# A change to a kernel

A Trainium2 kernel in raw Bass. Each change is traced through the code before it is run; then its result is given, and at the end why.

## The inputs

The reference program's inputs, by name, type and shape:

~~~text
x: float32 [32, 128, 128]
ctx_1024: float32 [32, 120, 128]
fside_BxSxS2_0: float32 [32, 128, 120]
mask_1x1xSxS2_bk0: bool [1, 1, 128, 120]
mask_BxS2_bf0: bool [32, 120]
g_xattn: float32 [2]
g_ffn: float32 [2]
L0_xattn_w_q: float32 [128, 128]
L0_xattn_w_k: float32 [128, 128]
L0_xattn_w_v: float32 [128, 128]
L0_xattn_w_o: float32 [128, 128]
L0_ffn_gate_w: float32 [64, 128]
L0_ffn_gate_b: float32 [64]
L0_ffn_w1: float32 [64, 88, 128]
L0_ffn_w2: float32 [64, 128, 88]
L0_ffn_w3: float32 [64, 88, 128]
L0_ffn_ws1: float32 [176, 128]
L0_ffn_ws2: float32 [128, 176]
L0_ffn_ws3: float32 [176, 128]
L1_xattn_in_proj_weight: float32 [384, 128]
L1_xattn_in_proj_bias: float32 [384]
L1_xattn_out_w: float32 [128, 128]
L1_xattn_out_b: float32 [128]
L1_xattn_head_scales: float32 [16]
L1_ffn_Wr: float32 [128, 8]
L1_ffn_W1: float32 [8, 128, 512]
L1_ffn_b1: float32 [8, 512]
L1_ffn_W2: float32 [8, 512, 128]
L1_ffn_b2: float32 [8, 128]
~~~

## The kernel

This version passes the check below. Parts that the changes do not touch are left out, as marked.

~~~python
from contextlib import ExitStack
import concourse.bass as bass
from concourse import mybir
F32 = mybir.dt.float32
BF16 = mybir.dt.bfloat16
F32R = mybir.dt.float32r
U32 = mybir.dt.uint32
I32 = mybir.dt.int32
U8 = mybir.dt.uint8
ALU = mybir.AluOpType
ACT = mybir.ActivationFunctionType
AX = mybir.AxisListType
B, S, D = 32, 128, 128
KV = 120
H, DK = 16, 8
G = 4
N = B * S
# ... lines 18 to 20 left out
K1 = N * 2 // E1
# ... lines 22 to 31 left out
class Steps:
    def __init__(self, eng, sem, per_batch, b, base=0):
        self.eng, self.sem, self.per_batch, self.b, self.k, self.base = eng, sem, per_batch, b, 0, base
    def then(self, instruction, apart=False):
        self.k += 1
        instruction.then_inc(self.sem, 1)
        value = self.b * self.per_batch + self.k + self.base
        if apart:
            Apart.wait(self.eng, self.sem, value)
        else:
            self.eng.wait_ge(self.sem, value)
    def note(self, instruction):
        self.k += 1
        instruction.then_inc(self.sem, 1)
    def settle(self, apart=False):
        value = self.b * self.per_batch + self.k + self.base
        if apart:
            Apart.wait(self.eng, self.sem, value)
        else:
            self.eng.wait_ge(self.sem, value)
    def end(self):
        assert self.k == self.per_batch, (self.k, self.per_batch)
class Chain(Steps):
    steps, made = None, 0
# ... lines 56 to 85 left out
def draining(i, ahead=0):
# ... lines 87 to 103 left out
def setup_block(nc, t, d, sem, ps):
# ... lines 105 to 110 left out
    first = [
# ... lines 112 to 123 left out
    with nc.Block() as block:
        @block.sync
        def _(sp):
            tile, src = tokens(0)
            sp.dma_start(tile, src).then_inc(loaded, 16)
            for tile, src in first:
                sp.dma_start(tile[:], src).then_inc(loaded, 16)
            sp.dma_start(t.ctx[:, 0, :], d.ctxT[0]).then_inc(t.ctx_loaded, 16)
            sp.sem_inc(Apart.set_up, 1)
            sp.wait_ge(loaded, n_first)
        @block.tensor
        def _(pe):
            pe.wait_ge(perm_made, 1)
            nc.tensor.matmul(ps[0][:, 0:2], t.perm[:], t.qkvb[:, 0:2], start=True, stop=True).then_inc(permuted, 1)
        @block.gpsimd
        def _(pool):
            c = Steps(pool, consts, 0, 0)
            select = lambda out, op, fill, base, pattern, cm: c.then(nc.gpsimd.affine_select(
                out=out, in_=out, compare_op=op, fill=fill, base=base, pattern=pattern, channel_multiplier=cm))
            for tile in (t.ident, t.identb):
                c.then(nc.gpsimd.memset(tile[:], 0.0))
                select(tile[:], ALU.not_equal, 1.0, 0, [[-1, 128]], 1)
            c.then(nc.gpsimd.memset(t.kmask4[:], 1.0))
            select(t.kmask4[:], ALU.is_ge, 0.0, 0, [[-DK, G], [-32, G]], 1)
            nc.gpsimd.affine_select(out=t.kmask4[:], in_=t.kmask4[:], compare_op=ALU.is_ge, fill=0.0, base=DK - 1,
                                    pattern=[[DK, G], [32, G]], channel_multiplier=-1).then_inc(consts_made, 1)
            c.then(nc.gpsimd.memset(t.minus_half[:], -0.5))
            nc.gpsimd.iota(t.iota_s[:], pattern=[[1, K1]], base=0, channel_multiplier=0).then_inc(numbered, 1)
            c.then(nc.gpsimd.memset(t.zeros[:], 0.0))
            t.consts_made = c.k
            t.value_bias_made, t.out_bias_made = 5, 11
        @block.scalar
        def _(act):
            act.wait_ge(numbered, 1)
            nc.scalar.activation(t.slotno[:], t.iota_s[:], ACT.Copy).then_inc(slots_made, 1)
            act.wait_ge(loaded, n_first)
            nc.scalar.activation(t.gate[:], t.graw[:], ACT.Tanh).then_inc(gates, 1)
            for q in range(1, 8):
                tile, src = tokens(q)
                act.dma_start(tile, src).then_inc(t.tokens_loaded, 16)
        @block.vector
        def _(dve):
            c = Chain(dve)
            c.then(nc.vector.memset(t.Vb[:], 0.0))
            c.then(nc.vector.memset(with_ones(t.Vb[:])[:, :, DK:DK + 1], 1.0))
            dve.wait_ge(loaded, n_first)
            c.then(nc.vector.tensor_scalar(t.mask0[:], t.mask_u8[:], NEG, -NEG, ALU.mult, ALU.add))
            c.then(nc.vector.tensor_copy(t.mask_f[:], t.mask_u8[:]))
            c.then(nc.vector.tensor_reduce(t.rowany[:], t.mask_f[:], AX.X, ALU.max))
            dve.wait_ge(consts_made, 1)
            c.then(nc.vector.tensor_reduce(t.kmask[:], t.kmask4[:], AX.X, ALU.add))
            c.then(nc.vector.tensor_copy(grouped(t.wqT[0][:]), by_group(t.wq_in[0][:])))
            c.then(nc.vector.tensor_copy(grouped(t.wkT[0][:]), by_group(t.wk_in[0][:])))
            nc.vector.tensor_copy(grouped(t.perm[:]), by_group(t.ident[:])).then_inc(perm_made, 1)
            dve.wait_ge(permuted, 1)
            c.then(nc.vector.tensor_copy(t.qkb[:], ps[0][:, 0:2]))
            c.then(nc.vector.tensor_scalar(t.qbs[:], t.qkb[:, 0:1], -DK ** -0.5, None, ALU.mult))
            dve.wait_ge(gates, 1)
            c.end()
def attention_block(nc, L, t, d, sem_, ps):
    def sem(name):
        return sem_(f"{name}_{L}")
# ... lines 186 to 200 left out
    ev.turned = sem("turned")
# ... lines 202 to 216 left out
    base = (lambda per_batch0: 0) if L == 0 else (lambda per_batch0: B * per_batch0)
# ... lines 218 to 237 left out
    M, PV, TB, SC = ps[0], ps[1], ps[2:4], ps[4:8]
# ... lines 239 to 245 left out
    def used(eng, event, value):
# ... lines 247 to 250 left out
    with nc.Block() as block:
        @block.sync
        def _(sp):
# ... lines 254 to 306 left out
        def _(pe):
# ... lines 308 to 337 left out
            def turn(b, r):
# ... lines 339 to 350 left out
                for j in range(G):
                    mm = nc.tensor.transpose(TB[r % 2][0:KV, S * j:S * j + S], t.P[:, r, j, :], t.ident[:])
                mm.then_inc(ev.turned, 1)
            def values(b, v, r):
# ... lines 355 to 365 left out
                for j in range(G):
                    mm = nc.tensor.matmul(pv_ps[32 * j:32 * j + 32, S * (r // 2):S * (r // 2) + S],
# ... lines 368 to 420 left out
        def _(act):
# ... lines 422 to 444 left out
            def keep_turned(b, r):
# ... lines 446 to 449 left out
                else:
                    Apart.wait(act, ev.turned, G * b + r + 1)
                    Apart.wait(act, ev.pv, G * (b - 1) + r + 1)
                    nc.scalar.activation(t.PT[0:KV, r, :], TB[r % 2][0:KV, :], ACT.Copy,
                                         scale=at_col(t.kept, b)).then_inc(ev.pt_act, 1)
            def copy_x(b, u):
                act.wait_ge(ev.xT, b + 1)
                used(act, ev.qkv, b - 1)
                nc.scalar.activation(t.xnT[:, u, :], xT_ps, ACT.Copy).then_inc(ev.xTc, 1)
            def copy_x2(b, u):
# ... lines 460 to 462 left out
                nc.scalar.activation(t.xT2[:, u, :], xT2_ps, ACT.Copy).then_inc(ev.xT2c, 1)
            def router_exp(b, u):
# ... lines 465 to 468 left out
                nc.scalar.activation(t.ex[:, u, 0:sc_w], lg_ps, ACT.Exp, bias=t.negmax[:, u, :],
                                     accum_out=t.exsum[:, u, :]).then_inc(ev.rexp, 1)
# ... lines 471 to 494 left out
        def _(pool):
            def rstd(b, u, k, stats, stepsem, v=None):
                Apart.wait(pool, stats, b + 1)
                queries0 = L == 0 and k == 0
                c = Steps(pool, stepsem, 4 if queries0 else 1 if k == 0 else 3, b, base(4 if k == 0 else 3))
# ... lines 500 to 516 left out
                nc.gpsimd.tensor_tensor(normed, normed, t.rstd[:, k, u, :].broadcast_to([128, D]), ALU.mult).then_inc(made, 1)
                c.end()
            def split_bias(m, u):
# ... lines 520 to 525 left out
                nc.gpsimd.tensor_tensor(t.bp[:, u, 1, :], t.fb2[:, 0, :], t.bp[:, u, 0, :],
                                        ALU.subtract).then_inc(ev.bias_parts, 1)
                c.end()
            def head_keys(n, w):
                pool.wait_ge(ev.k_kept, n + 1)
                used(pool, ev.scores, G * (n - 1))
                nc.gpsimd.tensor_tensor(t.Km[:, w, :, :], t.Kf[:, w, :].unsqueeze(1).broadcast_to([D, G, KV]),
                                        t.kmask[:].unsqueeze(2).broadcast_to([D, G, KV]),
                                        ALU.mult).then_inc(ev.k_heads, 1)
            def expert_sum(m, u):
# ... lines 536 to 541 left out
                nc.gpsimd.tensor_tensor(t.ysum[:, u, :], t.ysum[:, u, :], t.yrows[:, u, 2 * D:3 * D],
                                        ALU.add).then_inc(ev.ysum, 1)
                c.end()
            def add_out_bias(n):
                Apart.wait(pool, ev.xn, n + 1)
                nc.gpsimd.tensor_tensor(at(t.X, n), at(t.X, n), t.outbg[:], ALU.add).then_inc(ev.outb, 1)
            def keep_choice(p, u, v):
                pool.wait_ge(ev.sel, p + 1)
                nc.gpsimd.tensor_tensor(t.payload[:, v, D:D + E0], t.ex[:, u, :],
                                        t.exrec[:, u, :].broadcast_to([128, E0]), ALU.mult).then_inc(ev.shares, 1)
# ... lines 552 to 558 left out
            def select(out, op, fill, offset, pattern, cm):
                const.then(nc.gpsimd.affine_select(out=out, in_=out, compare_op=op, fill=fill, base=offset,
                                                   pattern=pattern, channel_multiplier=cm))
# ... lines 562 to 671 left out
        def _(dve):
# ... lines 673 to 684 left out
            def add_experts(m, u):
                Apart.wait(dve, ev.ysum, m + 1)
                ve.scalar_tensor_tensor(at(t.X, m), t.ysum[:, u, :], ffn_gate, at(t.X, m), ALU.mult,
                                        ALU.add).then_inc(ev.y_used, 1)
            def experts_added(m):
                Apart.wait(dve, ev.y_used, m + 1)
            def norm1(n, u, c):
# ... lines 692 to 694 left out
                ve.tensor_scalar(t.xn[:, u, :], at(t.X, n), t.mv[:, 0, u, 0:1], t.rstd[:, 0, u, :],
                                 ALU.subtract, ALU.mult).then_inc(ev.xn, 1)
# ... lines 697 to 699 left out
            def keep_turned(i, r):
                dve.wait_ge(ev.turned, G * i + r + 1)
# ... lines 702 to 704 left out
                else:
                    ve.tensor_scalar(t.PT[0:KV, r, :], TB[r % 2][0:KV, :], at_col(t.kept, i), None,
                                     ALU.mult).then_inc(ev.pt_dve, 1)
# ... lines 708 to 724 left out
            def residual(p, u):
# ... lines 726 to 731 left out
                ve.scalar_tensor_tensor(at(t.X, p), o_ps, attn_gate, at(t.X, p), ALU.mult,
                                        ALU.add).then_inc(ev.resid, 1)
# ... lines 734 to 756 left out
            def choose0(p, u, c):
                c.settle()
                used(dve, ev.sel_kept, p - 1)
                ve.tensor_tensor(t.sel[:, u, :], t.marked[:], t.biased[:], ALU.not_equal).then_inc(ev.sel, 1)
# ... lines 761 to 830 left out
            def step(i, k):
# ... lines 832 to 851 left out
                if isinstance(i, int) and i == 0:
                    first = Steps(dve, ev.v0, 1, 2, base(1))
# ... lines 854 to 889 left out
def experts0_block(nc, t, d, sem, ps):
# ... lines 891 to 911 left out
    CUM = ps[7], ps[5], ps[4], ps[6]
    FIRST = ps[3][:, 0:E0 // 4]
    Z, Y, TP, PICK = ps[4], ps[5], ps[6], ps[7]
# ... lines 915 to 925 left out
    def pair(n):
# ... lines 927 to 930 left out
    with nc.Block(no_gpsimd_drain=True) as block:
        @block.sync
        def _(sp):
            for g in range(NG):
                u = g % 2
                if g >= 2:
                    sp.wait_ge(r_h, g - 1)
                sp.dma_start(t.w13[:, u, :, :], d.w13T[:, GE * g:GE * g + GE, :]).then_inc(r_w[u], 16)
                if g >= 2:
                    sp.wait_ge(r_y, g - 1)
                sp.dma_start(t.w2[:, u, :, :], d.w2T[:, GE * g:GE * g + GE, :]).then_inc(r_w2[u], 16)
        @block.gpsimd
        def _(pool):
            def fetch(g):
                pool.wait_ge(l_tok, g + 1)
                if g >= 4:
                    pool.wait_ge(r_T, g - 3)
                    pool.wait_ge(l_row, g - 3)
                for k in range(4 * g, 4 * g + 4):
                    nc.gpsimd.indirect_dma_start(
                        out=t.xp[:, k % 16, :], out_offset=None, in_=d.rows0_flat,
                        in_offset=bass.IndirectOffsetOnAxis(ap=t.place_tok[:, k:k + 1], axis=0),
                        bounds_check=N - 1, oob_is_err=False).then_inc(fetched[g % 4], 16)
            def place(g):
                pool.wait_ge(r_yo, g + 1)
                pool.wait_ge(l_row, g + 1)
                if g >= 2:
                    pool.wait_ge(placed[g % 2], 64 * (g // 2))
                for k in range(4 * g, 4 * g + 4):
                    nc.gpsimd.indirect_dma_start(
                        out=d.choices_flat, out_offset=bass.IndirectOffsetOnAxis(ap=t.place_row[:, k:k + 1], axis=0),
                        in_=t.yo[:, g % 2, k % 4, :], in_offset=None,
                        bounds_check=N * K0 - 1, oob_is_err=False).then_inc(placed[g % 2], 16)
            fetch(0)
            fetch(1)
            for g in range(NG):
                if g + 2 < NG:
                    fetch(g + 2)
                place(g)
            for u in range(2):
                pool.wait_ge(placed[u], 64 * (NG // 2))
        @block.tensor
        def _(pe):
            def running_counts(j):
                for q in range(4 * j, 4 * j + 4):
                    mm = nc.tensor.matmul(CUM[j][:, 128 * (q % 4):128 * (q % 4) + 128],
                                          t.selall[:, 4 * q:4 * q + 4, :].rearrange("p e b -> p (e b)"), t.upto[:],
                                          start=True, stop=True)
                mm.then_inc(l_cum, 1)
            def picks(n):
# ... lines 981 to 985 left out
                for h in range(2):
                    q = (k + h) // 2
                    mm = nc.tensor.matmul(PICK[:, 129 * h:129 * h + 129],
                                          t.tile_of[:, q, 2 * h:2 * h + 2, :].rearrange("p e r -> p (e r)"),
                                          t.cumb[:, q, :], start=True, stop=True)
                mm.then_inc(l_pick, 1)
            def hidden(b, c):
# ... lines 993 to 995 left out
                for k, bank in enumerate(pair(n)):
                    mm = nc.tensor.matmul(bank[0:I0, :], t.ws13T[:, (2 * k + c) * I0:(2 * k + c + 1) * I0], rhs,
                                          start=True, stop=True)
                mm.then_inc(s_h, 1)
            def project(b):
# ... lines 1001 to 1005 left out
                for k in range(T4):
                    for c in range(2):
                        mm = nc.tensor.matmul(Z[:, D * k:D * k + D], t.uT[:, c, S * k:S * k + S],
                                              t.ws2T[:, c, :], start=(c == 0), stop=(c == 1))
                mm.then_inc(s_z, 1)
            def places(g):
# ... lines 1012 to 1016 left out
                for k in range(4):
                    mm = nc.tensor.transpose(TP[:, 128 * k:128 * k + 128], t.xp[:, 4 * (g % 4) + k, 0:D], t.ident[:])
                mm.then_inc(r_T, 1)
            def expert_hidden(g):
# ... lines 1021 to 1024 left out
                for e in range(GE):
                    for k, bank in enumerate(pair(n)):
                        mm = nc.tensor.matmul(bank[0:I0, CAP * e:CAP * e + CAP],
                                              t.w13[:, g % 2, e, k * I0:(k + 1) * I0],
                                              t.xpT[:, g % 2, CAP * e:CAP * e + CAP], start=True, stop=True)
                mm.then_inc(r_h, 1)
            def outputs(g):
# ... lines 1032 to 1035 left out
                for e in range(GE):
                    h = CAP * (e % 2)
                    mm = nc.tensor.matmul(Y[h:h + CAP, D * (e // 2):D * (e // 2) + D],
                                          t.gT[:, g % 2, CAP * e:CAP * e + CAP], t.w2[:, g % 2, e, :],
                                          start=True, stop=True)
                mm.then_inc(r_y, 1)
# ... lines 1042 to 1044 left out
            nc.tensor.matmul(FIRST, t.earlier[:], t.tile_count[:], start=True, stop=True).then_inc(l_first, 1)
# ... lines 1046 to 1071 left out
        @block.scalar
        def _(act):
            def silu(b, c):
                n = use(b, c)
                act.wait_ge(s_h, 2 * b + c + 1)
                free(act, n)
                nc.scalar.activation(t.silu[:, n % 2, :], pair(n)[0][0:I0, :], ACT.Silu).then_inc(s_e, 1)
            for b in range(AHEAD):
                silu(b, 0)
                silu(b, 1)
            for g in range(NG):
                act.wait_ge(r_T, g + 1)
                if g >= 2:
                    act.wait_ge(r_h, g - 1)
                nc.scalar.activation(t.xpT[:, g % 2, :], TP[:, :], ACT.Copy).then_inc(r_Tc, 1)
                n = last_uses[g]
                act.wait_ge(r_h, g + 1)
                free(act, n)
                nc.scalar.activation(t.silu[:, n % 2, :], pair(n)[0][0:I0, :], ACT.Silu).then_inc(r_e, 1)
                if g + AHEAD < NB:
                    silu(g + AHEAD, 0)
                    silu(g + AHEAD, 1)
        @block.vector
        def _(dve):
            ve = nc.vector
            c = Chain(dve)
            def gated(b, half):
# ... lines 1099 to 1102 left out
                ve.tensor_tensor(t.uT[:, half, :], pair(n)[1][0:I0, :], t.silu[:, n % 2, :], ALU.mult).then_inc(s_u, 1)
            def add_shared(b):
                dve.wait_ge(s_z, b + 1)
                rows = t.X[:, T4 * b:T4 * b + T4, :].rearrange("p k d -> p (k d)")
                ve.scalar_tensor_tensor(rows, Z[:, :], t.gate[:, 1:2], rows, ALU.mult, ALU.add).then_inc(s_zadd, 1)
# ... lines 1108 to 1112 left out
            def keep_counts(j):
                ve.tensor_tensor(t.cumb[:, 4 * j:4 * j + 4, 0:128], CUM[j][:].rearrange("p (q s) -> p q s", q=4),
                                 t.tile_first[:, 4 * j:4 * j + 4].unsqueeze(2).broadcast_to([128, 4, 128]),
                                 ALU.add).then_inc(l_cumb, 1)
            def tiles(g):
                cols = slice(2 * g, 2 * g + 2)
                ranks = t.slotno[:, 0:CAP].unsqueeze(1).broadcast_to([128, 2, CAP])
                wide = lambda x: x[:, cols].unsqueeze(2).broadcast_to([128, 2, CAP])
                c.note(ve.tensor_tensor(t.from_first[:, cols, :], ranks, wide(t.tile_first), ALU.is_ge))
                c.then(ve.tensor_tensor(t.to_last[:, cols, :], ranks, wide(t.tile_last), ALU.is_lt))
                for e in range(4):
                    if e == 3:
                        c.settle()
                    made = ve.scalar_tensor_tensor(t.tile_of[:, cols, e, :], t.from_first[:, cols, :],
                                                   t.same[:, 32 * e:32 * e + 1], t.to_last[:, cols, :],
                                                   ALU.mult, ALU.mult)
# ... lines 1129 to 1131 left out
            def count(n):
                dve.wait_ge(l_pick, n + 1)
                for h in range(2):
                    bank = PICK[:, 129 * h:129 * h + 129]
                    ve.tensor_scalar(t.place_junk[:, 2 * (n % 3) + h, :], bank[:, 0:128], t.place_rank[:], bank[:, 128:129],
                                     ALU.is_le, ALU.add,
                                     accum_out=t.place_tokf[:, 2 * n + h:2 * n + h + 1]).then_inc(l_counted, 1)
            def tokens(g):
                dve.wait_ge(l_counted, 4 * g + 4)
                ve.tensor_scalar(t.place_tok[:, 4 * g:4 * g + 4], t.place_tokf[:, 4 * g:4 * g + 4], float(2 * N), None,
                                 ALU.add).then_inc(l_tok, 1)
# ... lines 1143 to 1146 left out
            def weights_and_rows(g):
                dve.wait_ge(fetched[g % 4], 64 * (g // 4 + 1))
                flat = t.xp[:].rearrange("p k w -> p (k w)")
                for h in range(2):
                    part = slice(CAP * h, CAP * h + CAP)
                    cols = slice(4 * g, 4 * g + 4)
                    first = 4 * (g % 4) * PAY0 + D + 8 * g + h
                    diagonal = lambda base: flat[part, base:base + 3 * (PAY0 + 2) + 1:PAY0 + 2]
                    c.note(ve.tensor_copy(t.wt[part, cols], diagonal(first)))
                    c.note(ve.scalar_tensor_tensor(t.place_rowf[part, cols], t.place_tokf[part, cols], float(K0),
                                                   diagonal(first + E0), ALU.mult, ALU.add))
                c.settle()
                ve.tensor_scalar(t.place_row[:, 4 * g:4 * g + 4], t.place_rowf[:, 4 * g:4 * g + 4],
                                 float(K0 * 2 * N - 1), None, ALU.add).then_inc(l_row, 1)
            def scale(g):
# ... lines 1162 to 1164 left out
                ve.tensor_tensor(t.yo[:, g % 2, :, :], Y[:, :].rearrange("p (k d) -> p k d", k=4),
                                 t.wt[:, 4 * g:4 * g + 4].unsqueeze(2).broadcast_to([128, 4, D]),
                                 ALU.mult).then_inc(r_yo, 1)
# ... lines 1168 to 1171 left out
            c.then(ve.tensor_tensor(t.tile_last[:], t.tile_first[:], t.tile_count[:], ALU.add))
# ... lines 1173 to 1187 left out
            for g in range(NG):
                weights_and_rows(g)
                if g + LISTS < NG:
                    tiles(g + LISTS)
                n = last_uses[g]
                dve.wait_ge(r_e, g + 1)
                if g >= 2:
                    dve.wait_ge(r_y, g - 1)
                ve.tensor_tensor(t.gT[:, g % 2, :], pair(n)[1][0:I0, :], t.silu[:, n % 2, :],
                                 ALU.mult).then_inc(r_u, 1)
                if g + AHEAD - 1 < NB:
                    add_shared(g + AHEAD - 1)
                if g + AHEAD < NB:
                    gated(g + AHEAD, 0)
                scale(g)
                if g + LISTS < NG:
                    count(2 * (g + LISTS))
                if g + AHEAD < NB:
                    gated(g + AHEAD, 1)
                if g + LISTS < NG:
# ... lines 1208 to 1219 stand in the diff
            every_other = t.scores1[:].rearrange("p e k -> p (e k)")
# ... lines 1221 to 1329 stand in the diff
    C1 = I1 // 128
    HALF = NT // 2
    PARTS = 4
    BP = B // PARTS
    ev = Named()
    ev.oh = sem("moe_oh")
    ev.counted = sem("moe_counted")
    ev.picked = sem("moe_picked")
    ev.listed = sem("moe_listed")
    ev.placing = sem("moe_placing")
    ev.gathered = [sem(f"moe_gathered{u}") for u in range(2)]
    ev.placed = [sem(f"moe_placed{u}") for u in range(2)]
    ev.turned = sem("moe_turned")
    ev.turned_copied = sem("moe_turned_copied")
    ev.hidden = sem("moe_hidden")
    ev.gelu = sem("moe_gelu")
    ev.out = sem("moe_out")
    ev.scaled = sem("moe_scaled")
    ev.weights = sem("moe_weights")
    ev.sums = [sem(f"moe_sums_loaded{q}") for q in range(PARTS)]
    ev.summed = sem("moe_summed")
# ... lines 1351 to 1353 left out
    HB, Y, TB = ps[0:4], ps[4:6], ps[6:8]
# ... lines 1355 to 1361 left out
    with nc.Block() as block:
        @block.sync
        def _(sp):
            def load(e):
                u = e % 2
                later(sp, ev.weights, 64 * e)
                later(sp, ev.scaled, 2 * (e - 1))
                sp.dma_start(t.w1x[:, u, :], d.w1x[e]).then_inc(ev.weights, 16)
                sp.dma_start(t.w2x[:, u, :, :].rearrange("p c d -> p (c d)"), d.w2x[e]).then_inc(ev.weights, 16)
                sp.dma_start(t.b1x[:, u, :], d.b1x[e]).then_inc(ev.weights, 16)
                sp.dma_start(t.b2x[:, u, :], d.b2x[e:e + 1, :].rearrange("o d -> (o d)").partition_broadcast(128)
                             ).then_inc(ev.weights, 16)
            def load_sums(e):
                sp.wait_ge(ev.placed[e % 2], gathers(e))
                for q in range(PARTS):
                    later(sp, ev.sums[q], 16 * e)
                    later(sp, ev.summed, PARTS * (e - 2) + q + 1)
                    sp.dma_start(columns(e)[:, BP * q:BP * q + BP, :],
                                 d.sums[BP * q:BP * q + BP, :, D * e:D * e + D].rearrange("b p d -> p b d")
                                 ).then_inc(ev.sums[q], 16)
# ... lines 1382 to 1387 left out
            for q in range(PARTS):
                sp.wait_ge(ev.summed, PARTS * (E1 - 1) + q + 1)
# ... lines 1390 to 1392 left out
        @block.tensor
        def _(pe):
            def pick(e, k, copied=0):
                if k % HALF == 0:
                    pe.wait_ge(ev.oh, 2 * e + k // HALF + 1)
                later(pe, ev.counted, NT * e + k - 1)
                later(pe, ev.turned_copied, copied)
# ... lines 1400 to 1403 left out
            def turn(e):
                pe.wait_ge(ev.gathered[e % 2], gathers(e))
                pe.wait_ge(ev.counted, NT * (e + 2) if e < 2 else min(NT * (e + 3), NT * E1))
                for s in range(2):
                    for k in range(4):
                        mm = nc.tensor.transpose(TB[s][:, 128 * k:128 * k + 128], t.xg[:, e % 2, 4 * s + k, 0:D],
                                                 t.ident[:])
                    mm.then_inc(ev.turned, 1)
            def hidden(e, s):
                if s == 0:
                    pe.wait_ge(ev.weights, 64 * (e + 1))
# ... lines 1415 to 1419 left out
            def out(e, s):
                pe.wait_ge(ev.gelu, 8 * e + 4 * s + 4)
                later(pe, ev.scaled, 2 * e + s - 1)
                for k in range(4):
# ... lines 1424 to 1426 left out
                    for c in range(C1):
                        mm = nc.tensor.matmul(Y[s][:, D * k:D * k + D], t.ge[:, s, c, 128 * k:128 * k + 128],
                                              t.w2x[:, e % 2, c, :], start=(c == 0), stop=(c == C1 - 1))
                    if k == 3:
                        mm.then_inc(ev.out, 1)
# ... lines 1432 to 1448 left out
        @block.scalar
        def _(act):
            def copy(e):
                for s in range(2):
                    act.wait_ge(ev.turned, 2 * e + s + 1)
                    later(act, ev.hidden, 8 * (e - 1))
                    nc.scalar.activation(t.xgT[:, e % 2, 512 * s:512 * s + 512], TB[s][:, :],
                                         ACT.Copy).then_inc(ev.turned_copied, 1)
            def gelu(e, s):
                for c in range(C1):
                    act.wait_ge(ev.hidden, 8 * e + 4 * s + c + 1)
                    later(act, ev.out, 2 * e + s - 1)
                    nc.scalar.activation(t.ge[:, s, c, :], HB[c][:, :], ACT.Gelu,
                                         bias=t.b1x[:, e % 2, c:c + 1]).then_inc(ev.gelu, 1)
            copy(0)
            for e in range(E1):
                gelu(e, 0)
                gelu(e, 1)
                if e + 1 < E1:
                    copy(e + 1)
        @block.gpsimd
        def _(pool):
            def gather(e):
                later(pool, ev.turned, 2 * (e - 1))
                later(pool, ev.gate_ready, e - 1)
                for k in range(NT):
                    if k % HALF == 0:
                        pool.wait_ge(ev.listed, 2 * e + k // HALF + 1)
                    nc.gpsimd.indirect_dma_start(
                        out=t.xg[:, e % 2, k, :], out_offset=None, in_=d.rows_flat,
                        in_offset=bass.IndirectOffsetOnAxis(ap=t.tokens[:, e, k:k + 1], axis=0),
                        ).then_inc(ev.gathered[e % 2], 16)
            def place(e):
                pool.wait_ge(ev.placing, 2 * e + 2)
                for k in range(NT):
                    if k % 4 == 0:
                        pool.wait_ge(ev.scaled, 2 * e + k // 4 + 1)
                    nc.gpsimd.indirect_dma_start(
                        out=d.sums_flat, out_offset=bass.IndirectOffsetOnAxis(ap=t.sum_rows[:, e, k:k + 1], axis=0),
                        in_=t.y1[:, e % 2, k, :], in_offset=None).then_inc(ev.placed[e % 2], 16)
            gather(0)
            gather(1)
            for e in range(E1):
                if e + 2 < E1:
                    gather(e + 2)
                place(e)
        @block.vector
        def _(dve):
            ve = nc.vector
            c = Chain(dve)
            def tiles(e):
                j, h = 32 * (e % 4), e // 4
                c.note(ve.tensor_copy(t.firsts[j:j + 32, e:e + 1], t.first[j:j + 32, h:h + 1]))
                c.note(ve.tensor_copy(t.lasts[j:j + 32, e:e + 1], t.last[j:j + 32, h:h + 1]))
# ... lines 1503 to 1505 left out
            def ranges(e, half):
# ... lines 1507 to 1509 left out
                ve.scalar_tensor_tensor(t.oh[:, part], t.slotno[:, part], t.lasts[:, e:e + 1], t.oh[:, part], ALU.is_lt,
                                        ALU.mult).then_inc(ev.oh, 1)
            def count(e, half):
                for k in range(HALF * half, HALF * half + HALF):
                    dve.wait_ge(ev.picked, NT * e + k + 1)
                    ve.tensor_scalar(t.junk2[:, k % 2, :], TB[k % 2][:, 0:128], t.rank[:, k:k + 1],
                                     TB[k % 2][:, 128:129], ALU.is_le, ALU.add,
                                     accum_out=t.tokf[:, e % 2, k:k + 1]).then_inc(ev.counted, 1)
            def keep_list(e, half):
                part = slice(HALF * half, HALF * half + HALF)
                dve.wait_ge(ev.counted, NT * e + HALF * (half + 1))
                ve.tensor_copy(t.tokens[:, e, part], t.tokf[:, e % 2, part]).then_inc(ev.listed, 1)
                ve.tensor_scalar(t.sum_rows[:, e, part], t.tokf[:, e % 2, part], float(E1), float(e), ALU.mult,
                                 ALU.add).then_inc(ev.placing, 1)
            def gates(e):
                dve.wait_ge(ev.gathered[e % 2], gathers(e))
                ve.tensor_scalar(t.gs[:, e % 2, :], t.xg[:, e % 2, :, D + e:D + e + 1].rearrange("p k o -> p (k o)"),
                                 t.gate[:, 3:4], None, ALU.mult).then_inc(ev.gate_ready, 1)
                dve.wait_ge(ev.gate_ready, e + 1)
            def scale(e, s):
# ... lines 1530 to 1537 left out
                ve.tensor_tensor(y, y, t.gs[:, e % 2, 4 * s:4 * s + 4].unsqueeze(2).broadcast_to([128, 4, D]),
                                 ALU.mult).then_inc(ev.scaled, 1)
            def add_sums(e):
                for q in range(PARTS):
                    part = slice(BP * q, BP * q + BP)
                    dve.wait_ge(ev.sums[q], 16 * (e + 1))
                    later(dve, ev.summed, PARTS * (e - 1) + q + 1)
                    ve.tensor_tensor(t.X[:, part, :], t.X[:, part, :], columns(e)[:, part, :], ALU.add).then_inc(ev.summed, 1)
# ... lines 1546 to 1568 left out
def flamingo_kernel(nc, **dram):
# ... lines 1570 to 1604 left out
    d.sums = nc.dram_tensor("expert_sums", [B, S, E1 * D], F32, kind="Internal").ap()
    d.sums_flat = d.sums.rearrange("b s (e d) -> (b s e) d", d=D)
    d.rows = nc.dram_tensor("token_rows", [B, S, PAY1], F32, kind="Internal").ap()
    d.rows_flat = d.rows.rearrange("b s w -> (b s) w")
    with ExitStack() as ctx:
        def sem(name):
            return ctx.enter_context(nc.semaphore(name))
        t = Named()
        Apart.set_up = sem("set_up")
        Chain.steps, Chain.made = sem("vector_chain"), 0
        t.chains = [sem(f"{x}_chain") for x in ("stats1", "normalise", "router", "rstd1", "rstd2")]
        def tile(where, name, shape, dt, partitions=128):
            return where.enter_context(nc.sbuf_tensor(name, [partitions] + shape, dt))
# ... lines 1618 to 1620 left out
        t.ident = tile(ctx, "ident", [128], F32)
        t.identb = tile(ctx, "identb", [128], BF16)
        t.identr = tile(ctx, "identr", [128], F32R)
        t.scores1 = tile(ctx, "scores1", [E1, B], F32)
# ... lines 1625 to 1627 left out
        t.rank = tile(ctx, "rank", [K1 // 128], F32)
        t.slotno = tile(ctx, "slotno", [K1], F32)
        t.same = tile(ctx, "same", [128], F32)
        t.same_b = tile(ctx, "same_b", [128], BF16)
        t.earlier = tile(ctx, "earlier", [128], F32)
        ps = [ctx.enter_context(nc.psum_tensor(f"bank{k}", [128, 512], F32)) for k in range(8)]
        with ExitStack() as ex0:
# ... lines 1635 to 1662 left out
            t.place_tok = tile(ex0, "place_tok", [E0 // 2], U32)
            t.place_rowf = tile(ex0, "place_rowf", [E0 // 2], F32)
            t.place_row = tile(ex0, "place_row", [E0 // 2], U32)
# ... lines 1666 to 1676 left out
            t.kept = tile(ex0, "kept", [B], F32, KV)
# ... lines 1678 to 1697 left out
            t.marked = tile(ex0, "marked", [E0], F32)
# ... lines 1699 to 1706 left out
            t.pad_u8 = tile(exb, "pad_u8", [B * KV], U8)
            t.padT_u8 = tile(exb, "padT_u8", [B], U8, KV)
            t.iota_r = tile(exb, "iota_r", [K1 // 128], I32)
            t.iota_t = tile(exb, "iota_t", [1], I32)
            t.wq_in, t.wk_in = [None, tile(exb, "wq_in1", [D], F32)], [None, tile(exb, "wk_in1", [D], F32)]
            with ExitStack() as exs:
                t.wq_in[0], t.wk_in[0] = tile(exs, "wq_in0", [D], F32), tile(exs, "wk_in0", [D], F32)
                t.perm = tile(exs, "perm", [128], F32)
                t.mask_u8 = tile(exs, "mask_u8", [KV], U8)
                t.mask_f = tile(exs, "mask_f", [KV], F32)
                t.iota_s = tile(exs, "iota_s", [K1], I32)
                setup_block(nc, t, d, sem, ps)
            with ExitStack() as exa:
                t.PT = tile(exa, "PT0", [G, 512], F32)
                t.P = tile(exa, "P0", [G, G, KV], F32)
                attention_block(nc, 0, t, d, sem, ps)
            exb.close()
            with ExitStack() as exe:
                t.tile_of = tile(exe, "tile_of", [E0 // 4, 4, CAP], BF16)
                t.from_first = tile(exe, "from_first", [E0 // 4, CAP], BF16)
                t.to_last = tile(exe, "to_last", [E0 // 4, CAP], BF16)
                t.xpT = tile(exe, "xpT", [2, 512], F32)
                t.yo = tile(exe, "yo", [2, 4, D], F32)
                t.place_junk = tile(exe, "place_junk", [6, 128], F32)
                experts0_block(nc, t, d, sem, ps)
            with ExitStack() as exa:
                t.PT = tile(exa, "PT1", [G, 512], F32)
                t.P = tile(exa, "P1", [G, G, KV], F32)
# ... lines 1735 to 1765 stand in the diff
            t.lasts = tile(ex1, "lasts", [E1], F32)
            t.counts_hi = tile(ex1, "counts_hi", [E1, 129], BF16)
            t.counts_lo = tile(ex1, "counts_lo", [E1, 129], BF16)
            t.oh = tile(ex1, "oh", [K1], BF16)
            t.junk2 = tile(ex1, "junk2", [2, 128], F32)
            t.tokf = tile(ex1, "tokf", [2, 8], F32)
            t.tokens = tile(ex1, "tokens", [E1, K1 // 128], U32)
            t.sum_rows = tile(ex1, "sum_rows", [E1, K1 // 128], U32)
            t.XS = tile(ex1, "XS", [B, D], F32)
            t.xg = tile(ex1, "xg", [2, 8, PAY1], F32)
            t.xgT = tile(ex1, "xgT", [2, K1], F32)
            t.ge = tile(ex1, "ge", [2, 4, 512], F32)
            t.y1 = tile(ex1, "y1", [2, 8, D], F32)
            t.gs = tile(ex1, "gs", [2, 8], F32)
            t.w1x = tile(ex1, "w1x", [2, I1], F32)
            t.w2x = tile(ex1, "w2x", [2, 4, D], F32)
            t.b1x = tile(ex1, "b1x", [2, 4], F32)
            t.b2x = tile(ex1, "b2x", [2, D], F32)
            choice_block(nc, t, d, sem, ps)
            experts1_block(nc, t, d, sem, ps)
# ... lines 1786 to 1829 left out
~~~

## The check

Each version is built for the chip and then run in the instruction-level simulator with its race detector on. The run must end, and the outputs must be finite and agree with the reference within bounds. A version can fail by a data race, a semaphore race, a deadlock, NaN or inf, wrong values, a read of memory that it has not written, or a refusal by the build. The simulator fills memory that was never written with NaN and refuses most reads of bytes that still belong to an earlier tile.

## Change 1, to the kernel above

~~~diff
--- before.py
+++ after.py
@@ -1208,12 +1208,17 @@
                     count(2 * (g + LISTS) + 1)
                     tokens(g + LISTS)
             c.end()
+BASE = 512.0
+PHASE_STEPS = (3, 4, 4, 4)
+def digit_steps(p):
+    return [4.0 ** (PHASE_STEPS[p] - 1 - j) * BASE ** -p for j in range(PHASE_STEPS[p])]
 def choice_block(nc, t, d, sem, ps):
-    turned, kept, copied, summed, k_v, k_cnt, k_sum, p_step, halves_made, halves_moved = (sem(f"choice_{x}") for x in (
-        "scores_T", "scores_T_kept", "scores_T_copied", "sums", "bits_step", "bits_counts", "bits_sums",
-        "pool_step", "threshold_halves", "threshold_halves_moved"))
-    BITS = 30
-    STEPS, STEPS_A_TURN = BITS // 2, 5
+    turned, bytes_kept, digits_made, k_cnt, k_sum, moves_made, marked, moved, counted, summed = (
+        sem(f"choice_{x}") for x in (
+            "scores_T", "scores_kept", "digits_made", "counts", "sums", "moves_made", "marked", "marks_moved",
+            "marks_counted", "marks_summed"))
+    NSTEPS = sum(PHASE_STEPS)
+    GT, EQ, SUMS = ps[2], ps[3], ps[4]
     with nc.Block() as block:
         @block.tensor
         def _(pe):
@@ -1221,109 +1226,101 @@
             for h in range(2):
                 mm = nc.tensor.transpose(ps[0][:, 128 * h:128 * h + 128], every_other[:, h:256:2], t.ident[:])
             mm.then_inc(turned, 1)
-            for h in range(2):
-                mm = nc.tensor.transpose(ps[6][:, 128 * h:128 * h + 128],
-                                         t.scores1[:, 4 * h:4 * h + 4, :].rearrange("p e k -> p (e k)"), t.ident[:])
-            mm.then_inc(turned, 1)
-            with pe.Fori(0, STEPS, STEPS_A_TURN) as k:
-                for j in range(STEPS_A_TURN):
-                    pe.wait_ge(k_cnt, 3 * (k + (j + 1)))
-                    nc.tensor.matmul(ps[1][:, 0:3], t.same_b[:], t.cnt_b[:], start=True, stop=True).then_inc(k_sum, 1)
-            pe.wait_ge(halves_made, 1)
-            pe.wait_ge(p_step, 4)
-            for h in range(2):
-                mm = nc.tensor.matmul(ps[5][:, 2 * h:2 * h + 2], t.to_tiles[:, h, :], t.halves[:], start=True, stop=True)
-            mm.then_inc(halves_moved, 1)
-            for n, (weights, counts) in enumerate(((t.same, t.cnt), (t.earlier, t.cnt2), (t.earlier, t.cnt3))):
-                pe.wait_ge(copied, n + 2)
-                nc.tensor.matmul(ps[2 + n][:, 0:2], weights[:], counts[:], start=True, stop=True).then_inc(summed, 1)
-        @block.scalar
-        def _(act):
-            act.wait_ge(turned, 2)
-            nc.scalar.activation(t.sT[:].rearrange("p h q -> p (h q)"), ps[6][:, 0:256], ACT.Copy).then_inc(kept, 1)
+            for n in range(NSTEPS):
+                pe.wait_ge(k_cnt, 3 * (n + 1))
+                nc.tensor.matmul(ps[1][:, 0:3], t.same_b[:], t.cnt_b[:], start=True, stop=True).then_inc(k_sum, 1)
+            pe.wait_ge(moves_made, 5)
+            for n, (bank, marks) in enumerate(((GT, t.gt), (EQ, t.eq))):
+                pe.wait_ge(marked, n + 1)
+                for h in range(2):
+                    for x in range(2):
+                        mm = nc.tensor.matmul(bank[:, 128 * h:128 * h + 128], t.to_tiles[:, h, x, :],
+                                              marks[:, 128 * x:128 * x + 128], start=(x == 0), stop=(x == 1))
+                mm.then_inc(moved, 1)
+            pe.wait_ge(counted, 1)
+            nc.tensor.matmul(SUMS[:, 0:2], t.same[:], t.cnt[:, 0:2], start=True, stop=True)
+            nc.tensor.matmul(SUMS[:, 2:6], t.earlier[:], t.cnt[:], start=True, stop=True).then_inc(summed, 1)
         @block.gpsimd
         def _(pool):
-            c = Steps(pool, p_step, 0, 0)
+            nc.gpsimd.memset(t.to_tiles[:], 0.0).then_inc(moves_made, 1)
+            pool.wait_ge(moves_made, 1)
             for h in range(2):
-                c.then(nc.gpsimd.memset(t.to_tiles[:, h, :], 0.0))
-                v = t.to_tiles[:, h, :].rearrange("p (g r) -> p g r", g=4)
-                c.then(nc.gpsimd.affine_select(out=v, in_=v, compare_op=ALU.not_equal, fill=1.0, base=-64 * h,
-                                               pattern=[[-16, 4], [0, 32]], channel_multiplier=1))
+                for x in range(2):
+                    v = t.to_tiles[:, h, x, :].rearrange("p (g j c) -> p g j c", g=4, c=2)[:, :, :, x]
+                    nc.gpsimd.affine_select(out=v, in_=v, compare_op=ALU.not_equal, fill=1.0, base=-64 * h,
+                                            pattern=[[-16, 4], [-1, 16]], channel_multiplier=1).then_inc(moves_made, 1)
+            pool.wait_ge(bytes_kept, 1)
+            for p in range(1, 4):
+                nc.gpsimd.tensor_scalar(t.digits[:, p - 1, :], t.s16[:].bitcast(U8)[:, 3 - p:1024:4], BASE ** -p,
+                                        BASE ** -p, ALU.mult, ALU.add).then_inc(digits_made, 1)
         @block.vector
         def _(dve):
             ve = nc.vector
             c = Chain(dve)
+            dve.wait_ge(turned, 1)
+            ve.tensor_copy(t.s16[:], ps[0][:, 0:256]).then_inc(bytes_kept, 1)
+            for p in range(4):
+                c.note(ve.memset(t.base[:, p:p + 1], BASE ** -p))
+                for q in range(3):
+                    c.note(ve.memset(t.cand0[:, p, q:q + 1], BASE ** -p + (q + 1) * digit_steps(p)[0]))
+            for q in range(3):
+                c.note(ve.memset(t.ranks[:, q:q + 1], float(q + 1)))
+            dve.wait_ge(bytes_kept, 1)
+            c.then(ve.tensor_scalar(t.ahead[:], t.s16[:].bitcast(U8)[:, 3:1024:4], 1.0, 1.0, ALU.mult, ALU.add))
+            n = 0
+            for p in range(4):
+                steps = digit_steps(p)
+                base = t.base[:, p:p + 1]
+                for j, size in enumerate(steps):
+                    cand = t.cand0[:, p, :] if j == 0 else t.cand[:]
+                    for q in range(3):
+                        ve.tensor_scalar(t.junk16[:, q, :], t.ahead[:], cand[:, q:q + 1], 0.0, ALU.is_ge, ALU.add,
+                                         accum_out=t.cnt_b[:, q:q + 1]).then_inc(k_cnt, 1)
+                    if j >= 1:
+                        c.then(ve.scalar_tensor_tensor(base, t.pair[:], steps[j - 1], base, ALU.mult, ALU.add))
+                    if j + 1 < len(steps):
+                        c.note(ve.tensor_scalar(t.nexts[:], t.ranks[:], steps[j + 1], base, ALU.mult, ALU.add))
+                    n += 1
+                    dve.wait_ge(k_sum, n)
+                    c.then(ve.tensor_scalar(t.enough[:], ps[1][:, 0:3], float(K1), 0.0, ALU.is_ge, ALU.add,
+                                            accum_out=t.pair[:]))
+                    if j + 1 < len(steps):
+                        c.then(ve.scalar_tensor_tensor(t.cand[:], t.pair[:].broadcast_to([128, 3]), size, t.nexts[:],
+                                                       ALU.mult, ALU.add))
+                    else:
+                        c.then(ve.scalar_tensor_tensor(base, t.pair[:], size, base, ALU.mult, ALU.add))
+                if p < 3:
+                    dve.wait_ge(digits_made, p + 1)
+                    c.then(ve.scalar_tensor_tensor(t.within[:], t.ahead[:], base, t.digits[:, p, :], ALU.is_equal,
+                                                   ALU.mult))
+                    c.then(ve.scalar_tensor_tensor(t.ahead[:], t.ahead[:], base, t.within[:], ALU.subtract, ALU.add))
+            ve.tensor_scalar(t.gt[:], t.ahead[:], t.base[:, 3:4], None, ALU.is_gt).then_inc(marked, 1)
+            ve.tensor_scalar(t.eq[:], t.ahead[:], t.base[:, 3:4], None, ALU.is_equal).then_inc(marked, 1)
             c.note(ve.memset(t.firsts[:], float(N)))
             c.note(ve.memset(t.lasts[:], 0.0))
+            c.note(ve.memset(t.none[:], 0.0))
             c.note(ve.tensor_copy(t.counts_hi[:, :, 128:129].rearrange("p e o -> p (e o)"),
                                   t.tile_start[:].broadcast_to([128, E1])))
             c.note(ve.memset(t.counts_lo[:, :, 128:129].rearrange("p e o -> p (e o)"), 0.0))
-            c.note(ve.memset(t.thr16[:], 0))
-            c.note(ve.memset(t.bitu[:], 0))
-            c.note(ve.memset(t.bitf[:], float(2 ** (BITS - 2))))
-            for q in range(3):
-                c.note(ve.memset(t.stepf[:, q:q + 1], float((q + 1) * 2 ** (BITS - 2))))
             c.settle()
-            c.then(ve.tensor_copy(t.cand[:], t.stepf[:]))
-            dve.wait_ge(turned, 1)
-            ve.tensor_copy(t.s16[:], ps[0][:, 0:256]).then_inc(copied, 1)
-            dve.wait_ge(copied, 1)
-            def find_bits(k):
-                s = Steps(dve, k_v, 8, k)
-                for q in range(3):
-                    ve.tensor_scalar(t.junk16[:, q, :], t.s16[:], t.cand[:, q:q + 1].bitcast(F32), 0.0,
-                                     ALU.is_ge, ALU.add, accum_out=t.cnt_b[:, q:q + 1]).then_inc(k_cnt, 1)
-                s.note(ve.tensor_tensor(t.thr16[:], t.thr16[:], t.bitu[:], ALU.bitwise_or))
-                s.then(ve.tensor_scalar(t.nextu[:], t.stepf[:], 0.25, None, ALU.mult))
-                s.note(ve.tensor_tensor(t.nextu[:], t.nextu[:], t.thr16[:].broadcast_to([128, 3]), ALU.bitwise_or))
-                s.note(ve.tensor_scalar(t.stepf[:], t.stepf[:], 0.25, None, ALU.mult))
-                dve.wait_ge(k_sum, k + 1)
-                s.then(ve.tensor_scalar(t.enough[:], ps[1][:, 0:3], float(K1), 0.0, ALU.is_ge, ALU.add,
-                                        accum_out=t.pair[:]))
-                s.then(ve.tensor_scalar(t.bitu[:], t.pair[:], t.bitf[:], None, ALU.mult))
-                s.note(ve.tensor_scalar(t.bitf[:], t.bitf[:], 0.25, None, ALU.mult))
-                s.then(ve.tensor_tensor(t.cand[:], t.nextu[:], t.bitu[:].broadcast_to([128, 3]), ALU.bitwise_or))
-            with dve.Fori(0, STEPS, STEPS_A_TURN) as first:
-                for j in range(STEPS_A_TURN):
-                    find_bits(first + j)
-            c.then(ve.tensor_tensor(t.thr16[:], t.thr16[:], t.bitu[:], ALU.bitwise_or))
-            c.note(ve.tensor_scalar(t.half_u[:, 0:1], t.thr16[:], 15, None, ALU.logical_shift_right))
-            c.then(ve.tensor_scalar(t.half_u[:, 1:2], t.thr16[:], 32767, None, ALU.bitwise_and))
-            ve.tensor_copy(t.halves[:], t.half_u[:]).then_inc(halves_made, 1)
-            dve.wait_ge(halves_moved, 1)
-            moved = ps[5][:, 0:4].rearrange("p (h x) -> p h x", h=2)
-            c.note(ve.tensor_scalar(t.thr[:], moved[:, :, 0:1].rearrange("p h o -> p (h o)"), 32768.0, None, ALU.mult))
-            c.then(ve.tensor_copy(t.thr_lo[:], moved[:, :, 1:2].rearrange("p h o -> p (h o)")))
-            c.then(ve.tensor_tensor(t.thr[:], t.thr[:], t.thr_lo[:], ALU.bitwise_or))
-            dve.wait_ge(kept, 1)
+            for x, bank in enumerate((GT, EQ)):
+                dve.wait_ge(moved, x + 1)
+                for h in range(2):
+                    marks = bank[:, 128 * h:128 * h + 128]
+                    c.note(ve.tensor_tensor_scan(t.marks[:, x, h, :], marks, t.none[:], 0.0, ALU.add, ALU.max))
+            c.settle()
+            ve.tensor_copy(t.cnt[:].rearrange("p (x h) -> p x h", x=2),
+                           t.marks[:, :, :, 127:128].rearrange("p x h o -> p x (h o)")).then_inc(counted, 1)
+            dve.wait_ge(summed, 1)
+            c.then(ve.tensor_scalar(t.left[:], SUMS[:, 0:2], -1.0, float(K1), ALU.mult, ALU.add))
+            c.then(ve.tensor_tensor(t.used[:], SUMS[:, 4:6], t.left[:], ALU.min))
+            c.note(ve.tensor_tensor(t.first[:], SUMS[:, 2:4], t.used[:], ALU.add))
+            c.then(ve.tensor_tensor(t.left[:], t.left[:], t.used[:], ALU.subtract))
             for h in range(2):
-                thr = t.thr[:, h:h + 1].bitcast(F32)
-                c.note(ve.tensor_scalar(t.gt[:, h, :], t.sT[:, h, :], thr, 0.0, ALU.is_gt, ALU.add,
-                                        accum_out=t.cnt[:, h:h + 1]))
-                c.note(ve.tensor_scalar(t.eq[:, h, :], t.sT[:, h, :], thr, 0.0, ALU.is_equal, ALU.add,
-                                        accum_out=t.cnt2[:, h:h + 1]))
+                c.note(ve.scalar_tensor_tensor(t.cum[:, h, :], t.marks[:, 1, h, :], t.left[:, h:h + 1],
+                                               t.marks[:, 0, h, :], ALU.min, ALU.add))
             c.settle()
-            ve.memset(t.junk[:, 0, 0:1], 0.0).then_inc(copied, 1)
-            ve.memset(t.junk[:, 0, 1:2], 0.0).then_inc(copied, 1)
-            for h in range(2):
-                c.note(ve.tensor_tensor_scan(t.cum[:, h, :], t.eq[:, h, :], t.eq[:, h, :], 0.0, ALU.add, ALU.max))
-            c.settle()
-            dve.wait_ge(summed, 2)
-            c.then(ve.tensor_scalar(t.left[:], ps[2][:, 0:2], -1.0, float(K1), ALU.mult, ALU.add))
-            c.then(ve.tensor_tensor(t.left[:], t.left[:], ps[3][:, 0:2], ALU.subtract))
-            for h in range(2):
-                c.note(ve.scalar_tensor_tensor(t.eq[:, h, :], t.cum[:, h, :], t.left[:, h:h + 1], t.eq[:, h, :],
-                                               ALU.is_le, ALU.mult))
-            c.settle()
-            c.then(ve.tensor_tensor(t.gt[:], t.gt[:], t.eq[:], ALU.add))
-            for h in range(2):
-                c.note(ve.tensor_tensor_scan(t.cum[:, h, :], t.gt[:, h, :], t.gt[:, h, :], 0.0, ALU.add, ALU.max))
-            c.settle()
-            c.then(ve.tensor_copy(t.cnt3[:], t.cum[:, :, 127:128].rearrange("p h o -> p (h o)")))
-            ve.memset(t.junk[:, 0, 0:1], 0.0).then_inc(copied, 1)
-            dve.wait_ge(summed, 3)
-            c.note(ve.tensor_copy(t.first[:], ps[4][:, 0:2]))
-            c.then(ve.tensor_tensor(t.last[:], ps[4][:, 0:2], t.cnt3[:], ALU.add))
+            c.then(ve.tensor_tensor(t.last[:], t.first[:], t.cum[:, :, 127:128].rearrange("p h o -> p (h o)"), ALU.add))
             c.end()
 def experts1_block(nc, t, d, sem, ps):
     NT = K1 // 128
@@ -1735,31 +1732,28 @@
                 t.yrows = tile(exa, "yrows", [2, K0 * D], F32)
                 attention_block(nc, 1, t, d, sem, ps)
         with ExitStack() as ex1:
-            t.sT = tile(ex1, "sT", [2, 128], F32)
-            t.thr = tile(ex1, "thr", [2], U32)
-            t.thr_lo = tile(ex1, "thr_lo", [2], U32)
-            t.thr16 = tile(ex1, "thr16", [1], U32)
             t.s16 = tile(ex1, "s16", [256], F32)
-            t.junk16 = tile(ex1, "junk16", [3, 256], F32)
-            t.bitf = tile(ex1, "bitf", [1], F32)
-            t.stepf = tile(ex1, "stepf", [3], F32)
-            t.bitu = tile(ex1, "bitu", [1], U32)
-            t.nextu = tile(ex1, "nextu", [3], U32)
+            t.junk16 = tile(ex1, "junk16", [3, 256], BF16)
+            t.digits = tile(ex1, "digits", [3, 256], BF16)
+            t.ahead = tile(ex1, "ahead", [256], BF16)
+            t.within = tile(ex1, "within", [256], BF16)
+            t.base = tile(ex1, "base", [4], F32)
+            t.cand0 = tile(ex1, "cand0", [4, 3], F32)
+            t.cand = tile(ex1, "cand", [3], F32)
+            t.ranks = tile(ex1, "ranks", [3], F32)
+            t.nexts = tile(ex1, "nexts", [3], F32)
             t.enough = tile(ex1, "enough", [3], F32)
             t.pair = tile(ex1, "pair", [1], F32)
             t.cnt_b = tile(ex1, "cnt_b", [3], BF16)
-            t.cand = tile(ex1, "cand", [3], U32)
-            t.half_u = tile(ex1, "half_u", [2], U32)
-            t.halves = tile(ex1, "halves", [2], F32)
-            t.to_tiles = tile(ex1, "to_tiles", [2, 128], F32)
-            t.junk = tile(ex1, "junk", [2, 128], F32)
-            t.cnt = tile(ex1, "cnt", [2], F32)
-            t.cnt2 = tile(ex1, "cnt2", [2], F32)
-            t.cnt3 = tile(ex1, "cnt3", [2], F32)
-            t.gt = tile(ex1, "gt", [2, 128], F32)
-            t.eq = tile(ex1, "eq", [2, 128], F32)
+            t.to_tiles = tile(ex1, "to_tiles", [2, 2, 128], BF16)
+            t.gt = tile(ex1, "gt", [256], BF16)
+            t.eq = tile(ex1, "eq", [256], BF16)
+            t.marks = tile(ex1, "marks", [2, 2, 128], F32)
+            t.none = tile(ex1, "none", [128], F32)
+            t.cnt = tile(ex1, "cnt", [4], F32)
             t.cum = tile(ex1, "cum", [2, 128], F32)
             t.left = tile(ex1, "left", [2], F32)
+            t.used = tile(ex1, "used", [2], F32)
             t.first = tile(ex1, "first", [2], F32)
             t.last = tile(ex1, "last", [2], F32)
             t.firsts = tile(ex1, "firsts", [E1], F32)
~~~

### Trace

1. Hunks in order.
 - Module level: adds `BASE = 512.0`, `PHASE_STEPS = (3, 4, 4, 4)` and `digit_steps`.
 - `choice_block` head: ten semaphores replace ten. NSTEPS = 15. GT, EQ and SUMS are ps[2], ps[3] and ps[4].
 - PE: drops the ps[6] transposes and the Fori. Adds 15 unrolled counts into ps[1], 8 bf16 moves into GT and EQ, and 2 matmuls into SUMS.
 - Scalar: its function is removed, with the wait `turned` >= 2.
 - Pool: builds `to_tiles` [2,2,128] bf16 and three `digits` rows from bytes of `s16`.
 - DVE: byte-by-byte search on `ahead`, then marks, scans, `first`, `last` and `cum`.
 - Tiles: the ex1 list changes.

2. Names. New reads are `ahead, within, digits, base, cand0, cand, ranks, nexts, marks, none, used, gt, eq, cnt`, and each is allocated in ex1. Removed are `sT, thr, thr_lo, thr16, bitf, stepf, bitu, nextu, half_u, halves, junk, cnt2, cnt3`. No printed line outside the old block reads them; part of experts1_block is left out.
 Space: large tiles removed are sT 1024, junk16 3072, to_tiles 1024, junk 1024, gt 1024 and eq 1024, in all 8192 bytes. Added are 1536+1536+512+512+1024+512+512+2048+512 = 8704. Growth is about half a KiB. The printed ex1 tiles plus X come to roughly 100 KiB, far from 208 KiB.

3. Byte views. `t.s16[:].bitcast(U8)` is 1024 bytes wide. `[:, 3:1024:4]` gives 256 elements, and `3 - p` = 2, 1, 0 gives 256 each. Little-endian byte 3 is sign plus seven exponent bits. Does phase 0 cover it? Steps are 16, 4, 1, so digits 0..63, meaning bit patterns below 2^30. The removed search used `BITS = 30`, starting at multiples of 2^28, the same threshold range. Scores below 2.0 fit. A negative score would not, but the softmax numerator is an Exp, so shares are non-negative.

4. Is bf16 enough for `ahead`? Phase 0 holds 1..64, exact. Digits are (byte+1)·2^-9p, integers to 256 scaled by a power of two, exact in 8 significant bits. After phase 0, a tied element becomes 1/512..1/2, and others are at least 1 away. After phase 1, non-tied elements of the old class differ by at least 2^-9, while new digits reach 256·2^-18 = 2^-10. An outsider such as 1 - base is at least 0.5 and may round, but keeps its side. After phase 2 the gap is at least 2^-18 against digits up to 2^-19. A rounded outsider cannot equal a base. Tied elements give 0 + digit, exact, so `is_equal` against fp32 `base` holds.

5. Search by hand, p=0. cand0 = 17, 33, 49 and base = 1.
 - j=0: three counts raise `k_cnt` to 3; nexts = 1+(q+1)·4; PE's matmul needs 3 and gives `k_sum` 1; pair = number enough; cand = 16·pair + nexts.
 - j=1: counts on cand; base += pair·16; nexts = base+(q+1)·1; cand = 4·pair + nexts.
 - j=2: base += 4·pair, then after the count the else branch adds pair·1. Every pair is added once.
 Middle trip p=1, j=0: cand0 = 1/512 + (q+1)·64/512, n becomes 4, and `k_cnt` 12 is met. Last, p=3, j=3: n = 15, `k_cnt` 45, matching the PE range of 15.

6. Hazards in that loop. Is `cnt_b` overwritten while PE reads it? The next counts follow `dve.wait_ge(k_sum, n)`. `junk16` is rewritten only after that wait, which implies all three increments landed. ps[1] is read by `enough` under `c.then`, and PE's next matmul needs three later increments. `cand` is rewritten after `k_sum`. `base` is written under `then` before `nexts` reads it. The Trainium skill's page on VectorE says the DRAIN does not make a same-engine read-after-write safe, so these waits matter. Each dependent pair has one, given that Chain counts notes as Steps does; its body is left out. Counts up to 256 are exact in bf16, and `cnt_b` was already bf16.

7. Pool handshakes. `bytes_kept` is raised once and waited at 1 by both Pool and DVE. `digits_made` rises 1, 2, 3; DVE waits `p + 1` before reading `digits[:, p]`, written as `p - 1` for p = 1..3. The mapping agrees: row 0 holds byte 2 at 2^-9. Can increments come out of order? The skill's GPSIMD page has each instruction complete only when all eight cores are done, and each core takes its instructions in sequence, so the first cannot finish after the second.

8. `to_tiles`. The memset is waited at 1, then four selects bring `moves_made` to 5, which PE requires. The x=0 and x=1 selects name disjoint elements, and all depend only on the waited memset. Condition: p - 64h - 16g - j = 0 at column 32g+2j+x. Source partition q with half x is score column 2q+x = 128h+32g+2j+x. The destination is correct, for example h=1, g=3, j=15, x=1: p=127, column 127, overall 255.

9. PSUM groups. In GT, h=0 runs start/stop over x, then h=1 does. The h=1 start clears bits, not data, in that bank, and h=0 is already complete. PE writes EQ while DVE may scan GT, but these are separate banks. SUMS has two single-matmul groups on columns 0:2 and 2:6, and DVE reads only after `summed`. The scans take one PSUM input and `none` from SBUF; `used` and `first` also take one PSUM operand each, so the second-PSUM-input trap is not met.

10. Does the tail select correctly? The scan is max(state+mark, 0), a running count. `cnt` is [gt h0, gt h1, eq h0, eq h1], so SUMS 0:2 is total above, 2:4 earlier above, 4:6 earlier equal. left = 1024 - above; used = min(earlier equal, left); first = earlier above + used; cum = min(eq run, left-used) + gt run; last = first + cum[127]. The same start, end and cumulative meaning as before. `none` is memset and settled before the scans, and `marks` is settled before `cnt`. `left` is settled before it serves as a pointer scalar.

11. Removed waits. `turned` reaches 1 and only DVE waits on it. `copied`, `kept` and `k_v` have no remaining reader in the new block. `marked` 1 and 2, `moved` 1 and 2, `counted` 1 and `summed` 1 each have their producer earlier in the chain. No cycle: DVE issues marks before waiting on `moved`, and PE waits on `counted` only after both moves.

12. Weighing. No fault follows from the printed lines. The riskiest new access is the byte view of `s16` feeding the bf16 `digits`. It is closed for order by `pool.wait_ge(bytes_kept, 1)` and `dve.wait_ge(digits_made, p + 1)`, and for value by step 4. What stays open is whether the builder accepts the `bitcast(U8)` view and how finely the race detector sees the selects. The forecast is that the version should pass.

Verdict before the run: it passes the check (chance of passing: 82 in 100).

### Result

The version passed the check. It also gave the right result on a Trainium2 chip.

## Why change 1 passed

A near version failed with a data race:

~~~text
RaceCondition: Single-core race (core 0)
READ(none) without proper synchronization with prior op WRITE(none) which is DVE instruction #1759, but this READ is only synchronized with DVE instructions through #1755.
Prior Instruction I-10721 : DVE Memset out=[dt.float32@none_set:[[128, 128], [1, 128]]] mode=Const constant=0  update:S[vector_chain]++1
[cut]
~~~

From that version to this one:

~~~diff
--- before.py
+++ after.py
@@ -1303,4 +1303,5 @@
                                   t.tile_start[:].broadcast_to([128, E1])))
             c.note(ve.memset(t.counts_lo[:, :, 128:129].rearrange("p e o -> p (e o)"), 0.0))
+            c.settle()
             for x, bank in enumerate((GT, EQ)):
                 dve.wait_ge(moved, x + 1)
~~~

The easiest place to break is the tail scan. `ve.tensor_tensor_scan(t.marks[:, x, h, :], marks, t.none[:], 0.0, ALU.add, ALU.max)` reads `none`, which `c.note(ve.memset(t.none[:], 0.0))` writes on the same engine shortly before. `note` only increments; it does not wait. What keeps the read right is the `c.settle()` after the two `counts_lo` and `counts_hi` notes, ahead of the loop over GT and EQ.

The near version lacks only that line. Its message names the memset of `none` as DVE instruction #1759 and a read of it ordered only through #1755. The printed order is `t.gt`, `t.eq`, `firsts`, `lasts`, `none`, so #1755 is likely the `gt` marking, four places earlier. It raises `marked` to 1, PE waits for that and raises `moved`, and the scan waits for `moved`. The round trip through PE covers `gt` but not the memsets issued after it.

The message shows that the checker demands a synchronised order even between two DVE instructions. The Trainium skill's VectorE page gives the chip's side: the DRAIN does not make a same-engine read-after-write safe. The near version on a chip: not run.

The trace in hindsight. The forecast was right. Step 10 decided it: "`none` is memset and settled before the scans" names exactly the order that the near version lacks, though it gives it one clause, and step 12 put the greatest risk on the byte view instead. Step 11 counts the `moved` waits but does not note that they order only the marks.

The recounts hold: 8192 bytes removed against 8704 added, 15 rounds with `k_cnt` ending at 45, cand0 of 17, 33 and 49, and column 255 for the last move.

The result settles the open doubts of step 12: the build takes the `bitcast(U8)` view and the detector accepts the selects. Step 3 rested on left-out lines for scores that are not negative, and step 6 on the unprinted body of `Chain`.

To carry over. In a raw kernel where a memset is only noted and a later instruction of the same engine reads it, check for a covering wait (a settle or a `then`) or an explicit drain between them; a wait on another engine's semaphore need not cover the memset: here the wait on `moved` covers this engine's own work only through the marking that PE had waited for.
